# A change to a kernel

A Trainium2 kernel in Tile for eight cores. Each change is traced through the code before it is run; then its result is given, and at the end why.

## The inputs

From the reference program:

~~~python
kernel_name = 'mk_xattn_ffn_d1_seqx_r4_6c2756'
~~~

The reference program's inputs, by name, type and shape, before any split over the cores:

~~~text
x: bfloat16 [8, 256, 256]
ctx_1024: bfloat16 [8, 256, 256]
L0_xattn_wq: bfloat16 [256, 256]
L0_xattn_bq: bfloat16 [256]
L0_xattn_wk: bfloat16 [256, 256]
L0_xattn_bk: bfloat16 [256]
L0_xattn_wv: bfloat16 [256, 256]
L0_xattn_bv: bfloat16 [256]
L0_ffn_wqkv: bfloat16 [2, 256, 1536]
L0_ffn_q_scale: bfloat16 [2, 64]
L0_ffn_k_scale: bfloat16 [2, 64]
L0_ffn_wo: bfloat16 [2, 512, 256]
L0_ffn_ln_g: bfloat16 [2, 256]
L0_ffn_ln_b: bfloat16 [2, 256]
L0_ffn_w1: bfloat16 [2, 256, 1364]
L0_ffn_b1: bfloat16 [2, 1364]
L0_ffn_w2: bfloat16 [2, 682, 256]
L0_ffn_b2: bfloat16 [2, 256]
~~~

## The kernel

This version passes the check below.

~~~python
import numpy as np
import ml_dtypes
import concourse.bass as bass
import concourse.tile as tile
from concourse import mybir
BF = mybir.dt.bfloat16
F32 = mybir.dt.float32
ALU = mybir.AluOpType
ACTF = mybir.ActivationFunctionType
AX = mybir.AxisListType
NEG = -1e30
HID = 682
def input_shard_spec():
    core = ("core_a", "core_b", "hbm")
    return {"x": (core, None, None), "ctx_1024": (core, None, None)}
def _consts():
    bf = ml_dtypes.bfloat16
    p = np.arange(128)
    parts = {}
    parts["ident"] = np.eye(128)
    pm = np.zeros((128, 2))
    pm[:, 0] = (p // 16) % 2 == 0
    pm[:, 1] = (p // 16) % 2 == 1
    parts["pmask"] = pm
    sel32 = np.zeros((128, 16))
    for g in range(4):
        for h in range(16):
            sel32[32 * g + h, h] = -1.0
    sel64 = np.zeros((128, 8))
    for g in range(2):
        for h in range(8):
            sel64[64 * g + h, h] = -1.0
    parts["sel32"] = sel32
    parts["sel64"] = sel64
    parts["m_up"] = np.where(p[None, :] >= p[:, None], 0.0, NEG)
    parts["m_lo"] = np.where(p[None, :] <= p[:, None], 0.0, NEG)
    half = np.arange(0, 64, 2, dtype=np.float64)
    inv = 1.0 / 10000.0 ** (half / 64)
    t = np.arange(256, dtype=np.float64)
    fr = t[:, None] * inv[None, :]
    fr = np.concatenate([fr, fr], -1)
    base = (half + 0.4 * 64) / (1.4 * 64)
    power = (t - 128) / 64.0
    sc = base[None, :] ** power[:, None]
    sc = np.concatenate([sc, sc], -1)
    sgn = np.where(np.arange(64) < 32, 1.0, -1.0)[None, :]
    cos, sin = np.cos(fr), np.sin(fr) * sgn
    tabs = np.stack([cos * sc * 8.0, sin * sc * 8.0, cos / sc, sin / sc], 1)
    parts["tabs"] = tabs.reshape(2, 128, 256).transpose(1, 0, 2).reshape(128, 512)
    offs, o = {}, 0
    for k, v in parts.items():
        offs[k] = (o, o + v.shape[1])
        o += v.shape[1]
    packed = np.concatenate(list(parts.values()), axis=1).astype(bf)
    return packed, offs
SCHED = (
    (
        "0000ab00000p0010011111000010100110101111100111001110010010100100000000010100111011011011010100111000"
        "0100110111111100100100011101000101001000100010010010101110011100001100010110111110111110001010110010"
        "00010001111110111000001101101101010101011100111110110011010000001100111010100"
    ),
    (
        "1111111f"
    ),
    (
        "11111111111"
    ),
)
def kernel(tc, ins, outs):
    nc = tc.nc
    out = outs[0]
    packed, offs = _consts()
    d_packed = nc.inline_tensor(packed, name="c_packed")
    with (
        tc.tile_pool(name="const", bufs=1) as cp,
        tc.tile_pool(name="work", bufs=1) as wp,
        tc.tile_pool(name="stat", bufs=4) as sp,
        tc.tile_pool(name="small", bufs=1, space=bass.MemoryType.PSUM) as ps,
    ):
        def small(t, slot, shape, dt=F32):
            return ps.tile(shape, dt, tag=f"s{slot}{t}", name=f"s{slot}{t}")
        def order(later, earlier):
            tc.add_manual_dep(later.ins, earlier.ins.name, mybir.DependencyInfo(mybir.DependencyClass.NoSync, mybir.DependencyReason.DATA), reason="order")
        state = {"last": None, "set": None}
        def act(o, i, f, any_set=False, **kw):
            if any_set:
                return nc.scalar.activation(o, i, f, **kw)
            want = "gelu_and_others" if f == ACTF.Gelu else "natural_log_exp_and_others"
            if state["set"] != want:
                ld = nc.scalar.preload_act_table_set(want)
                for prev in state["last"] or ():
                    order(ld, prev)
                state["set"], state["ld"], state["last"] = want, ld, []
            ins_ = nc.scalar.activation(o, i, f, **kw)
            order(ins_, state["ld"])
            state["last"].append(ins_)
            return ins_
        x_sb = cp.tile([128, 2, 256], BF, name="x_sb")
        ctx_sb = cp.tile([128, 2, 256], BF, name="ctx_sb")
        ncol = packed.shape[1]
        cpk = cp.tile([128, ncol], BF, name="cpk")
        K = {k: cpk[:, a:b] for k, (a, b) in offs.items()}
        ident = K["ident"]
        def one(r, n=128):
            return ident[:, r:r + 1].broadcast_to([128, n])
        wq = cp.tile([128, 2, 256], BF, name="wq")
        wk = cp.tile([128, 2, 256], BF, name="wk")
        wv = cp.tile([128, 2, 256], BF, name="wv")
        srow = cp.tile([128, 128], BF, name="srow")
        bk_r = cp.tile([128, 256], BF, name="bk_r")
        bq_r = cp.tile([128, 256], BF, name="bq_r")
        bv_r = cp.tile([128, 256], BF, name="bv_r")
        vrow = cp.tile([128, 128], BF, name="vrow")
        b1row = cp.tile([128, 2, 1536], BF, name="b1row")
        onec = cp.tile([128, 1], BF, name="onec")
        nc.vector.memset(onec[:], 1.0)
        junk = cp.tile([128, 512], BF, name="junk")
        nc.vector.memset(junk[:], 0.0)
        nc.vector.memset(bk_r[:], 0.0)
        nc.gpsimd.memset(bv_r[:], 0.0)
        nc.gpsimd.memset(bq_r[:], 0.0)
        lnb = cp.tile([128, 1], F32, name="lnb")
        nc.vector.memset(lnb[:], 16.0 * float(np.log(2.0)))
        eps = cp.tile([128, 1], F32, name="eps")
        nc.vector.memset(eps[:], 1e-5)
        mhalf = cp.tile([128, 16], F32, name="mhalf")
        nc.vector.memset(mhalf[:], -0.5)
        nc.vector.memset(srow[:], 0.0)
        nc.vector.memset(vrow[:], 0.0)
        nc.vector.memset(b1row[:], 0.0)
        nc.vector.memset(b1row[0:1, :, HID:HID + 1], 0.125)
        nc.vector.memset(b1row[0:1, :, 768 + HID:768 + HID + 1], 8.0)
        def wload(e, t, src):
            e.dma_start(out=t, in_=src.rearrange("(k p) n -> p k n", p=128))
        c0 = offs["pmask"][1]
        nc.sync.dma_start(out=x_sb[:], in_=ins["x"][0].rearrange("(t p) d -> p t d", p=128))
        nc.scalar.dma_start(out=ctx_sb[:], in_=ins["ctx_1024"][0].rearrange("(t p) d -> p t d", p=128))
        nc.sync.dma_start(out=cpk[:, 0:c0], in_=d_packed[:, 0:c0])
        wload(nc.scalar, wk[:], ins["L0_xattn_wk"][:, :])
        nc.sync.dma_start(out=bk_r[0:1, :], in_=ins["L0_xattn_bk"][:].unsqueeze(0))
        wload(nc.scalar, wv[:], ins["L0_xattn_wv"][:, :])
        nc.sync.dma_start(out=bv_r[0:1, :], in_=ins["L0_xattn_bv"][:].unsqueeze(0))
        wload(nc.sync, wq[:], ins["L0_xattn_wq"][:, :])
        nc.sync.dma_start(out=bq_r[0:1, :], in_=ins["L0_xattn_bq"][:].unsqueeze(0))
        W = []
        for l in range(2):
            w = {}
            w["qkv"] = cp.tile([128, 2, 1536], BF, name=f"wqkv{l}")
            w["wo"] = cp.tile([128, 4, 256], BF, name=f"wo{l}")
            w["w1"] = cp.tile([128, 2, 1536], BF, name=f"w1{l}")
            w["w2"] = cp.tile([128, 6, 256], BF, name=f"w2{l}")
            nc.gpsimd.memset(w["w1"][:, :, HID:768], 0.0)
            nc.gpsimd.memset(w["w1"][:, :, 768 + HID:1536], 0.0)
            nc.gpsimd.memset(w["w2"][:, 5, :], 0.0)
            W.append(w)
        for l in range(2):
            w = W[l]
            if l == 0:
                nc.sync.dma_start(out=srow[0:1, :], in_=ins["L0_ffn_q_scale"][:, :].flatten().unsqueeze(0))
                nc.sync.dma_start(out=srow[1:2, :], in_=ins["L0_ffn_k_scale"][:, :].flatten().unsqueeze(0))
                nc.sync.dma_start(out=cpk[:, c0:ncol], in_=d_packed[:, c0:ncol])
                nc.sync.dma_start(out=vrow[0:4, :], in_=ins["L0_ffn_ln_g"][:, :].rearrange("l (c p) -> (l c) p", p=128))
                nc.sync.dma_start(out=vrow[4:8, :], in_=ins["L0_ffn_ln_b"][:, :].rearrange("l (c p) -> (l c) p", p=128))
                for j in range(2):
                    nc.sync.dma_start(out=b1row[0:1, :, 768 * j:768 * j + HID], in_=ins["L0_ffn_b1"][:, HID * j:HID * j + HID].unsqueeze(0))
            wload(nc.sync, w["qkv"][:], ins["L0_ffn_wqkv"][l])
            wload(nc.sync, w["wo"][:], ins["L0_ffn_wo"][l])
            for j in range(2):
                wload(nc.sync, w["w1"][:, :, 768 * j:768 * j + HID], ins["L0_ffn_w1"][l][:, HID * j:HID * j + HID])
            wload(nc.sync, w["w2"][:, 0:5, :], ins["L0_ffn_w2"][l][0:640])
            nc.sync.dma_start(out=w["w2"][0:42, 5, :], in_=ins["L0_ffn_w2"][l][640:682])
            nc.sync.dma_start(out=w["w2"][42:43, 5, :], in_=ins["L0_ffn_b2"][l:l + 1, :])
        def ln_apply(dst, src, mu, rs):
            nc.vector.tensor_scalar(dst, src, mu, rs, op0=ALU.subtract, op1=ALU.mult)
        mm = nc.tensor.matmul
        def warm(dst, src, n, extra=0):
            for _ in range(extra):
                mm(dst[:, 0:1], src[:, 0:128], src[:, 0:1], start=True, stop=True)
            for _ in range(n):
                mm(dst, src[:, 0:128], src, start=True, stop=True)
        recs = cp.tile([128, 64], F32, name="recs")
        ctxT = wp.tile([128, 2, 256], BF, name="ctxT")
        xnT = wp.tile([128, 2, 256], BF, name="xnT")
        xn = wp.tile([128, 2, 256], BF, name="xn")
        pmf = wp.tile([128, 2], F32, name="pmf")
        kT = wp.tile([128, 2, 2, 256], BF, name="kT")
        qT = wp.tile([128, 2, 256], BF, name="qT")
        vA = wp.tile([128, 2, 16, 17], BF, name="vA")
        nc.gpsimd.memset(vA[:, :, :, 16:17], 1.0)
        vec = wp.tile([128, 8], F32, name="vec")
        def prep_vec():
            pvec = small(1, "A", [128, 128], BF)
            nc.tensor.transpose(pvec[:], vrow[:], ident)
            nc.vector.tensor_copy(vec[:], pvec[:, 0:8])
        E = mybir.EngineType
        x1 = wp.tile([128, 2, 256], F32, name="x1")
        XTs = [wp.tile([128, 2, 258], BF, name=f"XT{l}") for l in range(2)]
        ys = [wp.tile([128, 256], BF, name=f"y{t}") for t in range(2)]
        L = []
        for l in range(2):
            d = {}
            d["oT"] = wp.tile([128, 4, 258], BF, name=f"oT{l}")
            nc.gpsimd.memset(d["oT"][:, :, 0:1], 0.0)
            nc.gpsimd.memset(XTs[l][:, :, 0:1], 0.0)
            d["vB"] = wp.tile([128, 2, 8, 65], BF, name=f"vB{l}")
            nc.gpsimd.memset(d["vB"][:, :, :, 64:65], 1.0)
            d["tb"] = wp.tile([128, 2, 2, 2, 64], BF, name=f"tb{l}")
            d["hat"] = [None, None]
            L.append(d)
        ld = nc.scalar.preload_act_table_set("natural_log_exp_and_others")
        state["set"], state["ld"], state["last"] = "natural_log_exp_and_others", ld, []
        def prep_tab():
            pq_ = small(0, "A", [128, 2, 2, 64])
            for j in range(2):
                mm(pq_[:, j], one(j), srow[:], start=True, stop=True)
            tv = K["tabs"].rearrange("p (t j a d) -> p t j a d", t=2, j=2, a=2)
            for l in range(2):
                for j in range(2):
                    nc.vector.tensor_tensor(L[l]["tb"][:, :, j], tv[:, :, j], pq_[:, j, l, None, None, :].broadcast_to([128, 2, 2, 64]), op=ALU.mult)
        b1c = wp.tile([128, 12], F32, name="b1c")
        def prep_bias():
            pb_ = small(0, "B", [128, 12])
            for l in range(2):
                for i in range(6):
                    mm(pb_[:, 6 * l + i:6 * l + i + 1], b1row[:, l, 768 + 128 * i:896 + 128 * i], one(0, 1), start=True, stop=True)
            nc.vector.tensor_copy(b1c[:], pb_[:])
        def chain(t, exact=False):
            a, b = 128 * t, 128 * t + 128
            def stat(shape, name, dt=F32):
                return sp.tile(shape, dt, name=f"{name}_{t}")
            def ln(src, dst):
                st, ag, rs = stat([128, 6], "st"), stat([128, 2], "ag"), stat([128, 1], "rs")
                nc.vector.bn_stats(st[:], src)
                yield
                nc.vector.bn_aggr(ag[:], st[:])
                yield
                nc.vector.tensor_scalar(ag[:, 1:2], ag[:, 1:2], 1e-5, None, op0=ALU.add)
                yield
                nc.gpsimd.tensor_tensor(rs[:], ag[:, 1:2], mhalf[:, 0:1], op=ALU.pow)
                yield
                ln_apply(dst, src, ag[:, 0:1], rs[:])
                yield
            if exact:
                mx = stat([128, 16], "mx")
                mxb = stat([128, 4, 32], "mxb", BF)
                nc.vector.memset(mxb[:], 0.0)
                for c in range(2):
                    for gp in range(2):
                        b0 = 8 * c + 4 * gp
                        for par in range(2):
                            u = small(t, "CD"[par], [128, 2, 256])
                            for gi in range(2):
                                g = 2 * gp + gi
                                sl = slice(32 * g, 32 * g + 32)
                                mm(u[:, gi, :], qT[sl, c, a:b], kT[sl, par, c, :], start=True, stop=True)
                            nc.vector.tensor_reduce(mx[:, b0:b0 + 4].rearrange("p (a b) -> p b a", b=2)[:, par], u[:], axis=AX.X, op=ALU.max)
                nc.vector.tensor_copy(mxb[:, :, 0:16], mx[:, None, :].broadcast_to([128, 4, 16]))
                pm = small(t, "A", [128, 128], BF)
                nc.tensor.transpose(pm[:], mxb[:].rearrange("p a b -> p (a b)"), ident)
                mT = wp.tile([128, 128], BF, name=f"mT{t}")
                nc.vector.tensor_copy(mT[:], pm[:])
            P = wp.tile([128, 2, 2, 2, 2, 2, 128], BF, name=f"P{t}")
            for gp in range(2):
                for kt in range(2):
                    u = [small(kt, z, [128, 2, 2, 128]) for z in "CD"]
                    for c in range(2):
                        for par in range(2):
                            for gi in range(2):
                                g = 2 * gp + gi
                                sl = slice(32 * g, 32 * g + 32)
                                mm(u[gi][:, c, par, :], kT[sl, par, c, 128 * kt:128 * kt + 128], qT[sl, c, a:b], start=True, stop=not exact)
                                if exact:
                                    h = 8 * c + 2 * g + par
                                    mm(u[gi][:, c, par, :], K["sel32"][sl, h:h + 1].broadcast_to([32, 128]), mT[sl, :], start=False, stop=True)
                    yield
                    for gi in range(2):
                        act(P[:, kt, gp, gi], u[gi][:], ACTF.Exp, scale=0.25)
                        yield
            po = small(t, "A", [128, 16, 32])
            for gg in range(2):
                for c in range(2):
                    for h in range(8 * c + 4 * gg, 8 * c + 4 * gg + 4):
                        g, par = (h % 8) // 2, h % 2
                        for kt in range(2):
                            mm(po[:, h, 0:17], P[:, kt, g // 2, g % 2, c, par, :], vA[:, kt, h, :], start=(kt == 0), stop=(kt == 1))
                yield
            rec = recs[:, 16 * t:16 * t + 16]
            nc.vector.reciprocal(rec, po[:, :, 16])
            yield
            tmp = stat([128, 16, 16], "tmp")
            nc.vector.tensor_tensor(tmp[:], po[:, :, 0:16], rec[:, :, None].broadcast_to([128, 16, 16]), op=ALU.mult)
            yield
            nc.vector.tensor_tensor(x1[:, t, :], tmp[:].rearrange("p h d -> p (h d)"), x_sb[:, t, :], op=ALU.add)
            yield
            Xb = stat([128, 256], "Xb", BF)
            yield from ln(x1[:, t, :], Xb[:])
            pt = small(t, "B", [128, 2, 128], BF)
            for c in range(2):
                nc.tensor.transpose(pt[:, c, :], Xb[:, 128 * c:128 * c + 128], ident)
            yield
            nc.vector.tensor_copy(XTs[0][:, :, 1 + a:1 + b], pt[:])
            yield
            for l in range(2):
                w, d, XT = W[l], L[l], XTs[l]
                oT, vB, tb = d["oT"], d["vB"], d["tb"]
                hs = (XT[:, 0, 1 + a:1 + b], XT[:, 1, a:b])
                u = [small(t, "B", [128, 512]), small(t, "A", [128, 512])]
                pvv = small(t, "C", [128, 512])
                raw = wp.tile([128, 2, 8, 64], BF, name=f"raw{l}{t}")
                sq = wp.tile([128, 16, 64], BF, name=f"sq{l}{t}")
                fl = "p h d -> p (h d)"
                for dst, j in ((u[1], 1), (u[0], 0), (pvv, 2)):
                    for k in range(2):
                        mm(dst[:], hs[k], w["qkv"][:, k, 512 * j:512 * j + 512], start=(k == 0), stop=(k == 1))
                    yield
                    if j == 1:
                        nc.scalar.copy(raw[:, 1].rearrange(fl), u[1][:])
                        yield
                        nc.vector.tensor_tensor(sq[:, 8:16], raw[:, 1], raw[:, 1], op=ALU.mult)
                        yield
                    elif j == 0:
                        nc.scalar.copy(raw[:, 0].rearrange(fl), u[0][:])
                        yield
                        nc.vector.tensor_tensor(sq[:, 0:8], raw[:, 0], raw[:, 0], op=ALU.mult)
                        yield
                nc.scalar.copy(vB[:, t, :, 0:64], pvv[:].rearrange("p (h d) -> p h d", d=64))
                yield
                uA = wp.tile([128, 2, 8, 64], BF, name=f"uA{l}{t}")
                uB = wp.tile([128, 2, 8, 64], BF, name=f"uB{l}{t}")
                n2 = stat([128, 16], "n2")
                rn = stat([128, 16, 2], "rn", BF)
                sf = stat([128, 16, 32], "sf", BF)
                def half(e, hf):
                    si, so = slice(32 * hf, 32 * hf + 32), slice(32 - 32 * hf, 64 - 32 * hf)
                    e.tensor_tensor(uB[:, :, :, so], raw[:, :, :, si], tb[:, t, :, 1, None, si].broadcast_to([128, 2, 8, 32]), op=ALU.mult)
                nc.vector.tensor_tensor(sf[:], sq[:, :, 0:32], sq[:, :, 32:64], op=ALU.add)
                yield
                for hf in range(2):
                    half(nc.gpsimd, hf)
                    yield
                nc.vector.tensor_reduce(n2[:], sf[:], axis=AX.X, op=ALU.add)
                yield
                nc.vector.tensor_scalar(n2[:], n2[:], 1e-24, None, op0=ALU.max)
                yield
                act(n2[:], n2[:], ACTF.Ln, scale=float(2.0 ** 32))
                yield
                act(rn[:], n2[:, :, None].broadcast_to([128, 16, 2]), ACTF.Exp, scale=-0.5, bias=lnb[:])
                yield
                nc.vector.tensor_tensor(uA[:], raw[:], tb[:, t, :, 0, None, :].broadcast_to([128, 2, 8, 64]), op=ALU.mult)
                yield
                ud = None if exact else [small(t, z, [128, 4, 128]) for z in "CD"]
                def mask(dsts, m):
                    for par in range(2):
                        mm(dsts[par], ident, K[m][:, None, :].broadcast_to([128, 4, 128]), start=True, stop=False)
                if not exact:
                    mask([z[:] for z in ud], "m_up")
                    yield
                nc.vector.tensor_tensor(uA[:], uA[:], uB[:], op=ALU.add)
                yield
                ht = wp.tile([128, 16, 64], BF, name=f"ht{l}{t}")
                hf_ = ht[:].rearrange("p h d -> p (h d)")
                hat = wp.tile([128, 8, 128], BF, name=f"hat{l}{t}")
                nc.vector.tensor_tensor(ht[:].rearrange("p h (a b) -> p h a b", b=2), uA[:].rearrange("p j h (a b) -> p (j h) a b", b=2), rn[:, :, None, :].broadcast_to([128, 16, 32, 2]), op=ALU.mult)
                yield
                pts = []
                for j in (1, 0):
                    pt = small(t, "AB"[j], [128, 4, 128], BF)
                    pts.append(pt)
                    for c in range(4):
                        nc.tensor.transpose(pt[:, c, :], hf_[:, 512 * j + 128 * c:512 * j + 128 * c + 128], ident)
                    yield
                nc.scalar.copy(hat[:, 4:8], pts[0][:])
                yield
                nc.vector.tensor_copy(hat[:, 0:4], pts[1][:])
                yield
                d["hat"][t] = hat
                if exact:
                    mxs = []
                    for bl in range(t + 1):
                        u = [small(t, z, [128, 4, 128]) for z in "CD"]
                        for par in range(2):
                            mm(u[par][:], ident, K["m_lo" if bl == t else "m_up"][:, None, :].broadcast_to([128, 4, 128]), start=True, stop=False)
                        for c in range(4):
                            for par in range(2):
                                sl = slice(64 * par, 64 * par + 64)
                                mm(u[par][:, c, :], hat[sl, c, :], d["hat"][bl][sl, 4 + c, :], start=False, stop=(c == 3))
                        mx = stat([128, 4, 2], "lmx")
                        for par in range(2):
                            nc.vector.tensor_reduce(mx[:, :, par], u[par][:], axis=AX.X, op=ALU.max)
                        mxs.append(mx)
                    if t:
                        nc.vector.tensor_max(mxs[0][:], mxs[0][:], mxs[1][:])
                    mxb = stat([128, 2, 64], "lmxb", BF)
                    nc.vector.memset(mxb[:], 0.0)
                    nc.vector.tensor_copy(mxb[:, :, 0:8], mxs[0][:].rearrange("p c par -> p (c par)")[:, None, :].broadcast_to([128, 2, 8]))
                    pm = small(t, "A", [128, 128], BF)
                    nc.tensor.transpose(pm[:], mxb[:].rearrange("p a b -> p (a b)"), ident)
                    mT = wp.tile([128, 128], BF, name=f"mT{t}")
                    nc.vector.tensor_copy(mT[:], pm[:])
                    ud = [small(t, z, [128, 4, 128]) for z in "CD"]
                    mask([z[:] for z in ud], "m_up")
                P = wp.tile([128, t + 1, 2, 4, 128], BF, name=f"lP{l}{t}")
                def scores(dsts, bl):
                    kh = d["hat"][bl]
                    for c in range(4):
                        for par in range(2):
                            sl = slice(64 * par, 64 * par + 64)
                            mm(dsts[par][:, c, :], kh[sl, 4 + c, :], hat[sl, c, :], start=False, stop=(c == 3 and not exact))
                            if exact:
                                h = 2 * c + par
                                mm(dsts[par][:, c, :], K["sel64"][sl, h:h + 1].broadcast_to([64, 128]), mT[sl, :], start=False, stop=(c == 3))
                scores([z[:] for z in ud], t)
                yield
                for par in range(2):
                    act(P[:, t, par], ud[par][:], ACTF.Exp)
                    yield
                if t:
                    us = [small(t, z, [128, 4, 128]) for z in "AB"]
                    mask([us[0][:], us[1][:]], "m_lo")
                    yield
                    scores([us[0][:], us[1][:]], 0)
                    yield
                    for par in range(2):
                        act(P[:, 0, par], us[par][:], ACTF.Exp)
                        yield
                bls = (1, 0) if t else (0,)
                ro = 32 + 16 * l + 8 * t
                o = wp.tile([128, 4, 2, 64], BF, name=f"o{l}{t}")
                pos = []
                for par in range(2):
                    po = small(t, "CD"[par], [128, 4, 128])
                    pos.append(po)
                    for c in range(4):
                        for bl in bls:
                            mm(po[:, c, 0:65], P[:, bl, par, c, :], vB[:, bl, 2 * c + par, :], start=(bl == bls[0]), stop=(bl == 0))
                    yield
                for par in range(2):
                    po = pos[par]
                    rec = recs[:, ro + 4 * par:ro + 4 * par + 4]
                    nc.vector.reciprocal(rec, po[:, :, 64])
                    yield
                    nc.vector.tensor_tensor(o[:, :, par], po[:, :, 0:64], rec[:, :, None].broadcast_to([128, 4, 64]), op=ALU.mult)
                    yield
                pt = small(t, "A", [128, 4, 128], BF)
                for c in range(4):
                    nc.tensor.transpose(pt[:, c, :], o[:, c].rearrange("p a d -> p (a d)"), ident)
                yield
                nc.scalar.copy(oT[:, :, 1 + a:1 + b], pt[:])
                yield
                ph = small(t, "B", [128, 256])
                for hv in range(2):
                    cs = slice(128 * hv, 128 * hv + 128)
                    s0 = 1 if hv == 0 else 0
                    mm(ph[:, cs], XT[:, hv, s0 + a:s0 + b], ident, start=True, stop=False)
                    for k in range(4):
                        mm(ph[:, cs], oT[:, k, s0 + a:s0 + b], w["wo"][:, k, cs], start=False, stop=(k == 3))
                yield
                hn = stat([128, 256], "hn", BF)
                lng = ln(ph[:], hn[:])
                next(lng)
                yield
                pr = small(t, "A", [128, 256])
                if l == 0:
                    px = pr[:].rearrange("p (c q) -> p c q", c=2)
                    for c in range(2):
                        cs = slice(128 * c, 128 * c + 128)
                        mm(px[:, c, :], ident, XT[:, c, 1 + a:1 + b], start=(c == 0), stop=False)
                        for k in range(4):
                            mm(px[:, c, :], w["wo"][:, k, cs], oT[:, k, 1 + a:1 + b], start=False, stop=False)
                else:
                    for k in range(4):
                        mm(pr[:], oT[:, k, 1 + a:1 + b], w["wo"][:, k, :], start=(k == 0), stop=False)
                    for c in range(2):
                        mm(pr[:, 128 * c:128 * c + 128], XT[:, c, 1 + a:1 + b], ident, start=False, stop=False)
                yield
                yield from lng
                hT = wp.tile([128, 2, 128], BF, name=f"hT{l}{t}")
                pts = [small(t, "BC"[c], [128, 128], BF) for c in range(2)]
                for c in range(2):
                    nc.tensor.transpose(pts[c][:], hn[:, 128 * c:128 * c + 128], ident)
                yield
                for c in range(2):
                    g_, b_ = vec[:, 2 * l + c:2 * l + c + 1], vec[:, 4 + 2 * l + c:5 + 2 * l + c]
                    if c:
                        act(hT[:, c, :], pts[c][:], ACTF.Identity, scale=g_, bias=b_, any_set=True)
                    else:
                        nc.vector.tensor_scalar(hT[:, c, :], pts[c][:], g_, b_, op0=ALU.mult, op1=ALU.add)
                    yield
                at = wp.tile([128, 6, 128], BF, name=f"at{l}{t}")
                gl = wp.tile([128, 6, 128], BF, name=f"gl{l}{t}")
                for h3 in range(2):
                    ks = slice(3 * h3, 3 * h3 + 3)
                    ug = small(t, "CB"[h3], [128, 3, 128])
                    ua = small(t, "DC"[h3], [128, 3, 128])
                    for j, u in ((1, ug), (0, ua)):
                        for i in range(3):
                            col = 768 * j + 128 * (3 * h3 + i)
                            for k in range(2):
                                mm(u[:, i, :], w["w1"][:, k, col:col + 128], hT[:, k, :], start=(k == 0), stop=(j == 1 and k == 1))
                            if j == 0:
                                mm(u[:, i, :], b1row[:, l, col:col + 128], one(0), start=False, stop=True)
                        yield
                        if j == 1:
                            for i in range(3):
                                n_ = 6 * l + 3 * h3 + i
                                act(gl[:, 3 * h3 + i, :], u[:, i, :], ACTF.Gelu, bias=b1c[:, n_:n_ + 1])
                                yield
                    nc.vector.tensor_tensor(at[:, ks, :], ua[:], gl[:, ks, :], op=ALU.mult)
                    yield
                for ks in ((0, 1, 2), (3, 4, 5)):
                    for k in ks:
                        if l == 0:
                            for c in range(2):
                                mm(px[:, c, :], w["w2"][:, k, 128 * c:128 * c + 128], at[:, k, :], start=False, stop=(k == 5 and c == 1))
                        else:
                            mm(pr[:], at[:, k, :], w["w2"][:, k, :], start=False, stop=(k == 5))
                    yield
                if l == 0:
                    nc.scalar.copy(XTs[1][:, :, 1 + a:1 + b], px)
                else:
                    nc.vector.tensor_tensor(ys[t][:], pr[:], x1[:, t, :], op=ALU.add)
                yield
        ch = [chain(0), chain(1)]
        def vproj(pv, t):
            for k in range(2):
                mm(pv[:, t, :], ctxT[:, k, 128 * t:128 * t + 128], wv[:, k, :], start=(k == 0), stop=False)
            mm(pv[:, t, :], one(0), bv_r[:], start=False, stop=True)
        evs = [cp.tile([128, 8, 256], BF, name=f"every{t}") for t in range(2)]
        engs = [nc.sync, nc.scalar]
        ok = cp.tile([128, 64], F32, name="ok")
        okm = cp.tile([128, 1], BF, name="okm")
        okg = cp.tile([1, 1], F32, name="okg")
        fl_my = cp.tile([1, 2], BF, name="fl_my")
        fl_all = cp.tile([1, 8, 2], BF, name="fl_all")
        bad = cp.tile([1, 1], mybir.dt.int32, name="bad")
        def gather(t):
            cuts = (0, 128) if t == 0 else (0, 64, 128)
            parts = [slice(a, b) for a, b in zip(cuts, cuts[1:])]
            with tc.collective(replica_groups=[list(range(8))], shared_outs=[evs[t][p] for p in parts], sems=len(parts)) as cc:
                for p, sem in zip(parts, cc.sems):
                    cc.remote_dma_broadcast_einops(evs[t][p], ys[t][p], remote_sem=sem, repeat="R p f -> S p R f")
                for p, sem in zip(parts, cc.sems):
                    cc.wait_inc(sem, 16, acquire=[evs[t][p]])
            for i, p in enumerate(parts):
                n_ = 2 if t == 0 else 1
                for h in range(n_):
                    rk = slice(8 // n_ * h, 8 // n_ * (h + 1))
                    rows_ = slice(128 * t + p.start, 128 * t + p.stop)
                    engs[(h + i) % 2].dma_start(out=out[rk, rows_, :].rearrange("r p d -> p r d"), in_=evs[t][p, rk, :])
        def advance(i):
            try:
                next(ch[i])
                return True
            except StopIteration:
                return False
        def flags():
            nc.vector.tensor_scalar(ok[:], recs[:], 2.0 ** -90, None, op0=ALU.is_ge)
            nc.vector.scalar_tensor_tensor(ok[:], recs[:], 2.0 ** 60, ok[:], op0=ALU.is_le, op1=ALU.mult)
            nc.vector.tensor_reduce(okm[:], ok[:], axis=AX.X, op=ALU.min)
            pc = small(0, "A", [1, 1])
            mm(pc[:], okm[:], onec[:], start=True, stop=True)
            nc.vector.tensor_scalar(fl_my[:], pc[:].broadcast_to([1, 2]), 127.5, None, op0=ALU.is_ge)
        def flag_send():
            with tc.collective(replica_groups=[list(range(8))], shared_outs=[fl_all[:]], sems=1) as cc:
                cc.remote_dma_broadcast_einops(fl_all[:], fl_my[:], remote_sem=cc.sems[0], repeat="R p f -> S p R f")
                cc.wait_inc(cc.sems[0], 16, acquire=[fl_all[:]])
        pvt = []
        def token(c):
            if c in "01":
                next(ch[int(c)], None)
            elif c == "a":
                pvt.append(small(1, "B", [128, 2, 256]))
                vproj(pvt[0], 0)
            elif c == "b":
                vproj(pvt[0], 1)
                nc.vector.tensor_copy(vA[:, :, :, 0:16], pvt[0][:].rearrange("p t (h d) -> p t h d", d=16))
            elif c == "p":
                prep_bias()
            elif c == "f":
                flags()
        with tc.manual_schedule(engines={E.PE, E.DVE, E.Activation, E.Pool}):
            st, ag, rs = (sp.tile([128, 2, n], F32, name=f"h{n}") for n in (6, 2, 1))
            for t in range(2):
                nc.vector.bn_stats(st[:, t], x_sb[:, t, :])
            for t in range(2):
                nc.vector.bn_aggr(ag[:, t], st[:, t])
            act(rs[:], ag[:, :, 1:2], ACTF.Ln, bias=eps[:])
            act(rs[:], rs[:], ACTF.Exp, scale=-0.5)
            warm(small(0, "C", [128, 512])[:], junk[:], 7, 32)
            pt = small(0, "A", [128, 2, 256], BF)
            for t in range(2):
                for c in range(2):
                    nc.tensor.transpose(pt[:, c, 128 * t:128 * t + 128], ctx_sb[:, t, 128 * c:128 * c + 128], ident)
            nc.scalar.copy(ctxT[:], pt[:])
            nc.vector.tensor_copy(pmf[:], K["pmask"])
            for t in range(2):
                ln_apply(xn[:, t, :], x_sb[:, t, :], ag[:, t, 0:1], rs[:, t])
            pt2 = small(0, "B", [128, 2, 256], BF)
            for t in range(2):
                for c in range(2):
                    nc.tensor.transpose(pt2[:, c, 128 * t:128 * t + 128], xn[:, t, 128 * c:128 * c + 128], ident)
            nc.vector.tensor_copy(xnT[:], pt2[:])
            pk = small(1, "A", [128, 2, 256])
            for c in range(2):
                for k in range(2):
                    mm(pk[:, c, :], wk[:, k, 128 * c:128 * c + 128], ctxT[:, k, :], start=(k == 0), stop=False)
                mm(pk[:, c, :], bk_r[:, 128 * c:128 * c + 128], one(0, 256), start=False, stop=True)
            act(kT[:, 0], pk[:], ACTF.Copy, scale=pmf[:, 0:1], any_set=True)
            nc.vector.tensor_scalar(kT[:, 1], pk[:], pmf[:, 1:2], None, op0=ALU.mult)
            pq = small(0, "C", [128, 2, 256])
            for c in range(2):
                for k in range(2):
                    mm(pq[:, c, :], wq[:, k, 128 * c:128 * c + 128], xnT[:, k, :], start=(k == 0), stop=False)
                mm(pq[:, c, :], bq_r[:, 128 * c:128 * c + 128], one(0, 256), start=False, stop=True)
            nc.scalar.copy(qT[:], pq[:])
            prep_vec()
            prep_tab()
            for c in SCHED[0]:
                token(c)
        gather(0)
        with tc.manual_schedule(engines={E.PE, E.DVE, E.Activation, E.Pool}):
            for c in SCHED[1]:
                token(c)
        flag_send()
        with tc.manual_schedule(engines={E.PE, E.DVE, E.Activation, E.Pool}):
            for c in SCHED[2]:
                token(c)
        gather(1)
        nc.vector.tensor_reduce(okg[:], fl_all[:, :, 0], axis=AX.X, op=ALU.min)
        nc.vector.tensor_scalar(bad[:], okg[:], 0.5, None, op0=ALU.is_lt)
        flag = nc.values_load(bad[:], min_val=0, max_val=1)
        with tc.If(flag > 0, preferred_fallthrough_block=False):
            state["set"], state["last"] = None, None
            ex = [chain(0, True), chain(1, True)]
            more = True
            while more:
                r = [next(g, "end") for g in ex]
                more = "end" not in r
            for t in range(2):
                gather(t)
~~~

## The check

Each version is built for the chip and then run in the instruction-level simulator with its race detector on. The run must end, and the outputs must be finite and agree with the reference within bounds. A version can fail by a data race, a semaphore race, a deadlock, NaN or inf, wrong values, a read of memory that it has not written, or a refusal by the build. The simulator fills memory that was never written with NaN and refuses most reads of bytes that still belong to an earlier tile. Tile gives a tile its slot at its first write; tiles of one tag take their slots in the order in which the code first writes them, while other ready work may be reordered; a deadlock over slots is found when the kernel is built.

## Change 1, to the kernel above

~~~diff
--- before.py
+++ after.py
@@ -559,7 +559,7 @@
             nc.vector.tensor_reduce(okm[:], ok[:], axis=AX.X, op=ALU.min)
             pc = small(0, "A", [1, 1])
             mm(pc[:], okm[:], onec[:], start=True, stop=True)
-            nc.vector.tensor_scalar(fl_my[:], pc[:].broadcast_to([1, 2]), 127.5, None, op0=ALU.is_ge)
+            nc.vector.tensor_scalar(fl_my[:], pc[:].broadcast_to([1, 2]), 128.5, None, op0=ALU.is_ge)
         def flag_send():
             with tc.collective(replica_groups=[list(range(8))], shared_outs=[fl_all[:]], sems=1) as cc:
                 cc.remote_dma_broadcast_einops(fl_all[:], fl_my[:], remote_sem=cc.sems[0], repeat="R p f -> S p R f")
~~~

### Trace

1. The only hunk changes the immediate of the last `tensor_scalar` in `flags()` from 127.5 to 128.5. It touches `fl_my` [1, 2] BF and `pc`, PSUM tag `sA0`. No shape, tag, semaphore or index changes.

2. Values of the flag. `ok` holds products of `is_ge` and `is_le`, each 0 or 1. `okm` is the row minimum, and `mm(pc[:], okm[:], onec[:], ...)` sums 128 partitions. The largest possible `pc` is 128. 128 >= 127.5 gave 1, while 128 >= 128.5 gives 0. `fl_my` is therefore always 0, on every core.

3. Consequence: `fl_all` is all 0, `okg` = 0, and `is_lt` 0.5 gives `bad` = 1. That is inside `max_val=1`. `tc.If(flag > 0, ...)` is taken on all eight cores alike. Could cores diverge and leave a peer waiting in a collective? No: the constant forces the same branch everywhere. The If body was already built before the change, so its slots, space and operand legality are unchanged. Only its execution is new.

4. Loop of the fallback: `r = [next(g, "end") for g in ex]`, `more = "end" not in r`. The loop stops when either chain ends. Chain 1 has four more yields per layer under `if t:` (mask, scores, two Exp), eight in all. With N yields in chain 0, round N+1 ends it, and chain 1 then stands at yield N+1 of N+8. Counting back from the end of layer 1: `ys` is N+8, the two w2 groups N+7 and N+6, the h3=1 product N+5, `ua` N+4, and the Gelus N+3, N+2, N+1. Chain 1 stops after the first Gelu of h3=1.

5. Does `gather(1)` then send unwritten data? `ys[1]` is one tile allocated outside `chain`. Its last writer is the fast chain's `nc.vector.tensor_tensor(ys[t][:], pr[:], x1[:, t, :], ...)`, completed before the first `gather(1)`. The unfinished fallback leaves it alone, so the fast value is sent again. Those are the values of the passing run. The fallback's `pr` is never read, so its missing w2 terms reach no output.

6. Is chain 0's exact `ys[0]` right? `mx` index is 8c+4gp+2gi+par, equal to `h = 8 * c + 2 * g + par`. `sel32[32g+h, h]` = -1 against `mT` gives minus the row maximum. `sel64` does the same with h = 2c+par. `mxb` is memset before its partial copy. The same subtracted value enters numerator and the ones column, so it cancels in the softmax. The lmx mask for bl == t is `m_lo` (key <= query), which is causal, and the key-major one is `m_up`. No wrong value shows.

7. Does chain 1 read a stale `hat`? In each round chain 0 runs first. `d["hat"][0]` is set in that round before chain 1 uses it, and in layer 1 chain 0 is further ahead. Column 128 of `XTs` and `oT` likewise comes from chain 0 first.

8. PSUM in the exact maximum: `u = small(t, "CD"[par], ...)`, then for gi = 0, 1 `mm(u[:, gi, :], qT[sl, c, a:b], kT[sl, par, c, :], ...)` with `sl` at 32g. For gp=0 these are row tiles 0 and 32, both into one bank, columns 0-255 and 256-511. The Trainium skill on PSUM says that different row tiles must not write one bank at the same time. The fast scores use `u[gi]`, one bank per row tile; this block does not. Could that count as a bank conflict? The columns are disjoint, and the tensor engine page has MATMULs start and complete in program order, but that does not forbid overlap in time. On silicon the hazard stays open; whether the race detector models it is not shown.

9. Second `start=True` in that bank: it clears bits, not data. Each matmul is a complete single product, so gi=0 survives.

10. Second gathers rewrite `evs[t]` and `out`. Both are tracked by Tile, and `shared_outs` declares the received tiles; the collective's internals are not printed. `state["set"], state["last"] = None, None` forces a table load before the first Exp, so no function runs without its set.

11. Weighing: the change forces the fallback, which recomputes rows 0-127 of each core's shard validly and resends finished rows for 128-255. The output should agree. The riskiest new access is the two row tiles sharing a bank in step 8, which would be a PSUM conflict if detected. The truncated chain is closed by the persistent `ys[1]`. A pass is more likely than B, with that risk left open.

Verdict before the run: it passes the check (chance of passing: 60 in 100).

### Result

The version failed with a data race.

~~~text
concourse.bass_interp.WorkerRaceCondition: Worker process crashed during simulation: 1 (exit code 1), 2 (exit code 1), 4 (exit code 1), 6 (exit code 1), 8 (exit code 1)
Worker 1 raised bass_rust.PsumBankConflict: PSUM bank conflict (core 0): PE WRITE(sC0_1313) and the earlier PE WRITE(sC0_1313) both use PSUM bank 0, partitions 0-31, and nothing orders them: the earlier instruction is PE instruction #1260 and engine PE is only synchronized with PE instructions through #1258. PSUM collision: two Tensor Engine matmuls from different row tiles (stationary operands at SBUF partitions 0 and 32, tiling mode 32x128) write the same PSUM bank quadrant (partitions 0-127 and 0-127) without ordering. The PE array runs different row tiles of one tiling mode concurrently; o [cut]
Prior Instruction I-1314 :  PE Matmult out=[dt.float32@sC0_1313_set:[[512, 128], [1, 256]]] in=[dt.bfloat16@kT_185_set:[[1024, 32], [1, 256]], dt.bfloat16@qT_186_set:[[512, 32], [1, 128]]] start_tensor_calc=True stop_tensor_calc=True tile_size=(32, 128) tile_position=(0, 0) ldweights=False  layer=timed_kernel
Current Instruction I-1315 :  PE Matmult out=[dt.float32@sC0_1313_set+256:[[512, 128], [1, 256]]] in=[dt.bfloat16@kT_185_set+32768:[[1024, 32], [1, 256]], dt.bfloat16@qT_186_set+16384:[[512, 32], [1, 128]]] start_tensor_calc=True stop_tensor_calc=True tile_size=(32, 128) tile_position=(32, 0) ldweights=False  update:S[PE_88]+=2 layer=timed_kernel
Prior Instruction Traceback:
File "kernel.py", line 637, in kernel
r = [next(g, "end") for g in ex]
File "kernel.py", line 255, in chain
mm(u[:, gi, :], qT[sl, c, a:b], kT[sl, par, c, :], start=True, stop=True)
~~~

## Trying a fix

Step 8 found this. Prior I-1314 (`tile_position=(0, 0)`) and current I-1315 (`(32, 0)`) are gi=0 and gi=1 writing `sC0_1313` at columns 0 and 256. The 128.5 immediate makes this block execute. Repair: one bank per row tile, as the fast scores have.

~~~diff
--- before.py
+++ after.py
@@ -248,11 +248,11 @@
                     for gp in range(2):
                         b0 = 8 * c + 4 * gp
-                        for par in range(2):
-                            u = small(t, "CD"[par], [128, 2, 256])
-                            for gi in range(2):
-                                g = 2 * gp + gi
-                                sl = slice(32 * g, 32 * g + 32)
-                                mm(u[:, gi, :], qT[sl, c, a:b], kT[sl, par, c, :], start=True, stop=True)
-                            nc.vector.tensor_reduce(mx[:, b0:b0 + 4].rearrange("p (a b) -> p b a", b=2)[:, par], u[:], axis=AX.X, op=ALU.max)
+                        for gi in range(2):
+                            u = small(t, "CD"[gi], [128, 2, 256])
+                            g = 2 * gp + gi
+                            sl = slice(32 * g, 32 * g + 32)
+                            for par in range(2):
+                                mm(u[:, par, :], qT[sl, c, a:b], kT[sl, par, c, :], start=True, stop=True)
+                            nc.vector.tensor_reduce(mx[:, b0 + 2 * gi:b0 + 2 * gi + 2], u[:], axis=AX.X, op=ALU.max)
                 nc.vector.tensor_copy(mxb[:, :, 0:16], mx[:, None, :].broadcast_to([128, 4, 16]))
                 pm = small(t, "A", [128, 128], BF)
~~~

Each `u` now receives one row tile, and the next tile of its tag waits for the `tensor_reduce`. Tags, shapes and the count of instructions stay; `mx` still fills index 8c+4gp+2gi+par. The later exact scores already keep one row tile per bank: `u[gi]` and `u[par]`. What the conflict may have hidden is the rest of the fallback: wrong values, the truncated chain 1, or the repeated gathers. A pass is likelier than not. Chance of passing: 77 in 100.

The patched version passed the check.

The run confirms that the patched version passes with the fallback arm taken; it was not run on a chip. The patch cures the fault: each bank now receives one row tile until its `tensor_reduce` has read it. It gives up no part of the change, and the 128.5 stays. The pass does not prove chain 1's exact result, since that chain stops early and `ys[1]` keeps the fast values.

## Why change 1 failed

The rule that decides the case is the PSUM page's: two matmuls from different row tiles of one tiling mode must not write one bank and quadrant unordered, even at disjoint columns. The message shows that queue order is no such ordering: both are PE instructions, #1260 the earlier, and it reports that nothing orders them.

The fault would show on a chip too: that page measured such a pair raising error 1004 at four or more fp32 columns, and here each matmul writes 256. In the kernel at the top the same lines stand, protected only because the arm was not taken.

The trace in hindsight. Step 8 found the pair: two row tiles, "both into one bank". It then went wrong by leaving it open: "whether the race detector models it is not shown". The check names a data race among its failures, and the PSUM page states the rule and its measured error, so on silicon the hazard was not open either. The tensor engine page adds that matmuls in different row groups start about 4 ns apart, so in-order completion gives no safety to matmuls of 256 columns. The contrast with the scores' `u[gi]` was already noted and should have decided the matter.

Step 11 then ranked a certain collision in the code below a hope about the checker. Step 9's "gi=0 survives" holds for the written bits only, not for colliding writes.

Step 3's "Only its execution is new" was the right lead: under the threshold of 127.5 the passing run had not exercised the arm's code. Steps 4 and 5, on the truncated chain 1, describe something that the patched version leaves in place, and its pass agrees with them.

To carry over. When a change makes code execute that no passing run has exercised, check each PSUM bank in it for matmuls of one tiling mode from different row tiles. Queue order on the tensor engine does not separate them in one bank and quadrant, even at disjoint columns.
